# A change to a kernel

A Trainium2 kernel in raw Bass. Each change is traced through the code before it is run; then its result is given, and at the end why.

## The inputs

From the reference program:

~~~python
kernel_name = 'mk_decoder_preln_d2_seqx_r4_db0a2b'
~~~

The reference program's inputs, by name, type and shape:

~~~text
x: float32 [16, 112, 256]
ctx_1024: float32 [16, 375, 256]
mask_Bx1xSxS2_if1: int32 [16, 1, 112, 375]
mask_Bx1xSxS2_bk0: bool [16, 1, 112, 375]
L0_attn_qkv_w: float32 [3072, 256]
L0_attn_z_w: float32 [1024, 256]
L0_attn_b_w: float32 [8, 256]
L0_attn_a_w: float32 [8, 256]
L0_attn_conv_w: float32 [3072, 1, 4]
L0_attn_dt_bias: float32 [8]
L0_attn_A_log: float32 [8]
L0_attn_norm_w: float32 [128]
L0_attn_out_w: float32 [256, 1024]
L0_xattn_Wv: float32 [256, 256]
L0_xattn_Wk: float32 [256, 256]
L0_xattn_Wq: float32 [256, 256]
L0_xattn_Wo: float32 [256, 256]
L0_xattn_bo: float32 [256]
L0_ffn_gate_w: float32 [8, 256]
L0_ffn_gate_b: float32 [8]
L0_ffn_expert_w: float32 [8, 256, 256]
L0_ffn_expert_b: float32 [8, 256]
L1_attn_Wq: float32 [256, 256]
L1_attn_Wk: float32 [256, 256]
L1_attn_Wv: float32 [256, 256]
L1_xattn_Wq: float32 [256, 256]
L1_xattn_bq: float32 [256]
L1_xattn_Wk: float32 [256, 256]
L1_xattn_bk: float32 [256]
L1_xattn_Wv: float32 [256, 256]
L1_xattn_bv: float32 [256]
L1_xattn_Wo: float32 [256, 256]
L1_xattn_bo: float32 [256]
L1_ffn_w1_w: float32 [1024, 256]
L1_ffn_w1_s: float32 [1024]
L1_ffn_w2_w: float32 [1024, 256]
L1_ffn_w2_s: float32 [1024]
L1_ffn_h1_w: float32 [1024, 1024]
L1_ffn_h1_s: float32 [1024]
L1_ffn_h2_w: float32 [1024, 1024]
L1_ffn_h2_s: float32 [1024]
L1_ffn_w3_w: float32 [256, 1024]
L1_ffn_w3_s: float32 [256]
~~~

## The kernel

This version passes the check below. Parts that the changes do not touch are left out, as marked.

~~~python
from contextlib import ExitStack
import numpy as np
import concourse.bass as bass
from concourse import mybir
F32 = mybir.dt.float32
BF16 = mybir.dt.bfloat16
I32 = mybir.dt.int32
U8 = mybir.dt.uint8
ACT = mybir.ActivationFunctionType
ALU = mybir.AluOpType
AXX = mybir.AxisListType.X
B, T, D = 16, 112, 256
S2 = 375
KD = D // 128
G = 4
GT = G * T
NG = B // G
# ... lines 18 to 26 left out
BLOCK = 14
PAIR = 2 * BLOCK
PAIRS = T // PAIR
HALF = BLOCK // 2
FAR = 2 * PAIR
AHEAD = 8
RINGS = 9
UNITS = HEADS * NG
LN_GDN, LN_MOE, LN_ATTN, LN_FFN = 0, 4, 8, 12
SIGNALS = """
const kq_w0 kq_w1 vz_w0 vz_w1 w_gdn w_x0 w_moe w_attn w_x1 w_ffn x_in0 x_in1 x_in2 x_in3 c_ident c_ba c_gdn setup_dve setup_act setup_pool out_done hidden_w0 hidden_w1
# ... lines 38 to 44 stand in the diff
logits route ex gateT_ps gateT bias bias_x expert moe_x
qk q_sb kk_sb v_ps v_sb A_S A_soft A_P A_PT_ps A_PT A_PV attn_x
w12 silu h0 h12 gelu y_ps y ffn_x
"""
def nth(unit, per, n=0):
    return unit * per + n + 1
class Box:
    pass
def p3(ap):
    return ap.rearrange("p (g t) -> p g t", g=G)
# ... lines 55 to 60 left out
def memory(nc, ctx):
# ... lines 62 to 66 left out
    k.before = sb("before", [T, T])
    k.upto = sb("upto", [T, T])
    k.minus_strict = sb("minus_strict", [T, T])
# ... lines 70 to 105 left out
    k.xT = sb("xT", [128, KD, GT])
    k.big_a = sb("big_a", [128, HT, GT])
    k.big_b = sb("big_b", [128, HT, GT])
    k.silu = sb("silu", [128, 2, GT])
    k.small = sb("small", [T, 16, G * EXPERTS])
    k.soft = sb("soft", [T, G, T])
    k.soft_max = sb("soft_max", [T, 4, G])
    k.ps = ctx.enter_context(nc.psum_tensor("ps", [128, 8, 512], F32))
    late = k.hw[1][:, :, :].rearrange("p a b -> p (a b)")
    late1 = k.hw[0][:, :, :].rearrange("p a b -> p (a b)")
    k.gdn_xT = late[:, 0:NG * KD * GT].rearrange("p (g k t) -> p g k t", g=NG, k=KD)
    spare = late[0:T, NG * KD * GT:]
    k.W0, k.W = (spare[:, n * G * DK:(n + 1) * G * DK] for n in range(2))
    k.On = k.xn[:, 0:2, :].rearrange("p a b -> p (a b)")
    k.beta_decay = k.small[:, 0:8, :].rearrange("p a b -> p (a b)").rearrange("p (n h g j) -> p n h g j", n=2, g=NG, j=G)
# ... lines 121 to 126 stand in the diff
    k.oT = k.big_b[:, 4, :]
    k.sz = [k.big_b[:, 5, :], k.big_b[:, 6, :]]
    k.NT = k.big_a[0:T, 4, :]
    k.N2 = k.big_b[0:T, 7, :]
    k.MM = k.big_a[0:T, 6, :]
    k.NI, k.TI = (k.big_a[:, 0, n * BLOCK * BLOCK:(n + 1) * BLOCK * BLOCK] for n in range(2))
    k.tri_tmp = k.big_a[:, 7, :]
    later = k.expert_w[:, :, :].rearrange("p a b -> p (a b)")
    k.DT = [spare[:, 2 * G * DK + n * B * T:2 * G * DK + (n + 1) * B * T].rearrange("p (s t) -> p s t", s=B) for n in range(2)]
# ... lines 136 to 145 stand in the diff
    k.kq_w, k.vz_w = ([w[:, p, :].rearrange("p (n k c) -> p n k c", n=2, k=KD) for p in range(2)] for w in (kq_w, vz_w))
    k.nd = nc.dram_tensor("blocks", (2, B, PAIRS, PAIR, PAIR), F32).ap()
    k.td, k.tn = (nc.dram_tensor(n, (2, 2, B, PAIRS, BLOCK, BLOCK), F32).ap() for n in ("inverses_t", "inverses"))
    k.on_d = nc.dram_tensor("joined", (2, B, PAIRS, BLOCK, BLOCK), F32).ap()
    k.ot_d = nc.dram_tensor("joined_t", (2, 2, B, PAIRS, BLOCK, HALF), F32).ap()
    taken = [0, 0]
    def room(n, where, dt=F32, parts=128):
        words = n if dt == F32 or dt == I32 else (n + 1) // 2
        words += words % 2
# ... lines 155 to 179 left out
    k.gateT = k.big_a[0:EXPERTS, 0, :]
    k.moe_xT = [k.big_a[:, 5:7, :], k.big_a[:, 1:3, :]]
    k.v_attn = k.big_a[0:T, 0:3, :].rearrange("p a b -> p (a b)")[:, 0:G * D].rearrange("p (g d) -> p g d", g=G)
    k.PTs = k.big_a[0:T, 4, :]
# ... lines 184 to 191 left out
        ins = dve.bn_stats(k.stats[:, j, :], k.x[:, first + j, :])
# ... lines 193 to 195 left out
        ins = dve.bn_aggr(k.mean_var[:, j, :], k.stats[:, j, :])
# ... lines 197 to 199 left out
def ln_dve_scale(dve, k, s, n, first):
    dve.wait_ge(s["ln_rstd"], n + 1)
    for j in range(G):
        ins = dve.tensor_scalar(k.xn[:, j, :], k.x[:, first + j, :], k.mean_var[:, j, 0:1], k.rstd[:, j:j + 1],
                                ALU.subtract, ALU.mult)
# ... lines 205 to 214 left out
        ins = pe.transpose(k.ps[:, bank, j * T:(j + 1) * T], k.xn[:, j, c * 128:(c + 1) * 128], k.ident[0:T, 0:T])
    ins.then_inc(s["lnT"], 1)
def ln_copy(eng, k, s, n, c, bank, dst, done):
    eng.wait_ge(s["lnT"], nth(n, KD, c))
    if done == "lnT_act":
        eng.activation(dst, k.ps[:, bank, 0:GT], ACT.Copy).then_inc(s[done], 1)
    else:
        eng.tensor_copy(dst, k.ps[:, bank, 0:GT]).then_inc(s[done], 1)
BATCH = 2 * G
def start_tiles(k):
    flat = k.silu[0:T, :, :].rearrange("p a b -> p (a b)")
    n = 2 * BATCH * HEADS
    gates = [flat[:, i * n:(i + 1) * n].rearrange("p (b s h) -> p b s h", b=2, s=BATCH) for i in range(4)]
    mean_var = flat[:, 4 * n:4 * n + 2 * B].rearrange("p (s c) -> p s c", c=2)
    var = flat[:, 4 * n + 2 * B:4 * n + 3 * B]
    rstd = flat[:, 4 * n + 3 * B:4 * n + 4 * B]
    stats = flat[:, 4 * n + 4 * B:4 * n + 10 * B].rearrange("p (s c) -> p s c", c=6)
    return gates, mean_var, var, rstd, stats
def start_xn(k, g):
# ... lines 234 to 240 stand in the diff
    gates, mean_var, var, rstd, stats = start_tiles(k)
    dve.wait_ge(s[f"x_in{g}"], 16)
    for q in range(G * g, G * g + G):
        ins = dve.bn_stats(stats[:, q, :], k.x[:, q, :])
    ins.then_inc(s["ln"], 1)
    dve.wait_ge(s["ln"], nth(g, 3, 0))
    for q in range(G * g, G * g + G):
        ins = dve.bn_aggr(mean_var[:, q, :], stats[:, q, :])
    ins.then_inc(s["ln"], 1)
# ... lines 250 to 252 left out
def start_dve_scale(dve, k, s, g):
    gates, mean_var, var, rstd, stats = start_tiles(k)
# ... lines 255 to 257 left out
    for j in range(G):
        q = G * g + j
        ins = dve.tensor_scalar(start_xn(k, g)[:, j, :], k.x[:, q, :], mean_var[:, q, 0:1], rstd[:, q:q + 1],
                                ALU.subtract, ALU.mult)
    ins.then_inc(s["xn"], 1)
def start_dve_gate_in(dve, k, s, b):
    (y, t1, t2, bb), _, _, _, _ = start_tiles(k)
    dve.wait_ge(s["ba_t"], 2 * b + 2)
    if b == 0:
        dve.wait_ge(s["c_ba"], 48)
    for g in (2 * b, 2 * b + 1):
        ba = k.ps[0:T, gate_bank(g), GT:GT + G * 16].rearrange("p (g c) -> p g c", g=G)
        at = slice(G * (g % 2), G * (g % 2) + G)
        dve.tensor_tensor(y[:, b, at, :], ba[:, :, HEADS:], k.dt_bias[:, :].unsqueeze(1).to_broadcast([T, G, HEADS]), ALU.add)
        ins = dve.tensor_copy(bb[:, b, at, :], ba[:, :, 0:HEADS])
    ins.then_inc(s["ba_in"], 1)
def start_dve_gate_out(dve, k, s, b):
# ... lines 275 to 278 left out
    dve.tensor_scalar(bb[:, b], bb[:, b], 1.0, None, ALU.add).then_inc(s["gates"], 1)
    dve.wait_ge(s["gates"], nth(b, 4, 0))
    dve.reciprocal(t1[:, b], bb[:, b]).then_inc(s["gates"], 1)
    dve.wait_ge(s["gates"], nth(b, 4, 1))
    dve.tensor_copy(k.gate_rows[:, 0, :, at], t1[:, b].rearrange("p s h -> p h s")).then_inc(s["gates"], 1)
    dve.wait_ge(s["setup_act"], 1)
    dve.scalar_tensor_tensor(k.gate_rows[:, 1, :, at], t2[:, b].rearrange("p s h -> p h s"), -1.0,
                             k.decay[:, :].unsqueeze(2).to_broadcast([T, HEADS, BATCH]), ALU.mult, ALU.mult).then_inc(s["gates"], 1)
def start_pool_root(pool, k, s, g):
    gates, mean_var, var, rstd, stats = start_tiles(k)
    at = slice(G * g, G * g + G)
    pool.wait_ge(s["ln"], nth(g, 3, 2))
    pool.tensor_tensor(rstd[:, at], var[:, at], k.minus_half[:, :], ALU.pow).then_inc(s["ln_rstd"], 1)
# ... lines 292 to 299 stand in the diff
        ins.then_inc(s["lnT"], 1)
def start_pe_gates(pe, k, s, g):
    if g == 0:
        pe.wait_ge(s["c_ba"], 48)
    pe.wait_ge(s["lnT_act"], g + 1)
    pe.wait_ge(s["lnT_dve"], g + 1)
    for c in range(KD):
        ins = pe.matmul(k.ps[0:16, gate_bank(g), 0:GT], k.ba_w[:, c, :], k.gdn_xT[:, g, c, :], start=(c == 0), stop=(c == KD - 1))
    ins.then_inc(s["ba"], 1)
def start_pe_tokens(pe, k, s, g):
    pe.wait_ge(s["ba_sb"], g + 1)
    for j in range(G):
        ins = pe.transpose(k.ps[0:T, gate_bank(g), GT + j * 16:GT + (j + 1) * 16], k.gate_cols[g % 2][:, PER_SEQ[j]], k.ident[0:16, 0:16])
    ins.then_inc(s["ba_t"], 1)
def start_act_copy(act, k, s, g):
    for c, done in enumerate(("lnT_act", "lnT_dve")):
        act.wait_ge(s["lnT"], nth(g, KD, c))
        act.activation(k.gdn_xT[:, g, c, :], k.ps[:, turn_banks(g)[c], 0:GT], ACT.Copy).then_inc(s[done], 1)
def start_act_gates(act, k, s, g):
    act.wait_ge(s["ba"], g + 1)
    if g >= 2:
        act.wait_ge(s["ba_t"], g - 1)
    act.activation(k.gate_cols[g % 2], k.ps[0:16, gate_bank(g), 0:GT], ACT.Copy).then_inc(s["ba_sb"], 1)
# ... lines 323 to 331 left out
PER_SEQ = [slice(j * T, (j + 1) * T) for j in range(G)]
K_, Q_, V_, Z_ = 1, 0, 0, 1
def is_unit(u):
    return 0 <= u < UNITS
def head_due(u, left):
    return (u + left) // NG if is_unit(u + left) and (u + left) % NG == 0 else None
def key_banks(a):
    return ((2, 1), (0, 7))[a % 2 if a < AHEAD else 0]
def key_tiles(k, a):
    n = a % 2 if a < AHEAD else 0
    return k.kT[n], k.qT[n]
def invert_row(dve, k, s, h, t):
    first = (2 * (BLOCK - 1) + 1) * h + 2 * (t - 1)
    if t == 1:
        dve.wait_ge(s["ni_in"], 32 * (h + 1))
        if h:
            dve.wait_ge(s["td_w"], 32 * h)
    if first:
        dve.wait_ge(s["tri"], first)
    NI = k.NI.rearrange("p (m t) -> p t m", m=BLOCK)[:, t, 0:t]
    TI = k.TI.rearrange("p (c m) -> p c m", c=BLOCK)
    tmp = k.tri_tmp[:, 0:t * t].rearrange("p (c m) -> p c m", c=t)
    dve.tensor_tensor(tmp, NI.unsqueeze(1).to_broadcast([128, t, t]), TI[:, 0:t, 0:t], ALU.mult).then_inc(s["tri"], 1)
    dve.wait_ge(s["tri"], first + 1)
    dve.tensor_reduce(TI[:, 0:t, t], tmp, AXX, ALU.add).then_inc(s["tri"], 1)
def rows_first(dve, k, s, h):
    dve.wait_ge(s["tri"], (2 * (BLOCK - 1) + 1) * (h + 1) - 1)
    dve.tensor_copy(k.TIn.rearrange("p (t c) -> p t c", t=BLOCK),
                    k.TI.rearrange("p (c t) -> p t c", c=BLOCK)).then_inc(s["tri"], 1)
def join(eng, k, s, h, part):
    first = 5 * h
    tmp = k.pair_tmp.rearrange("p (t a b) -> p t a b", t=HALF, a=BLOCK)
    def halves(t):
        return t.rearrange("p (t a) -> p t a", t=HALF)
    def product(rows, cols):
        eng.tensor_tensor(tmp, halves(rows).unsqueeze(2).to_broadcast([128, HALF, BLOCK, BLOCK]),
                          cols.rearrange("p (a b) -> p a b", a=BLOCK).unsqueeze(1).to_broadcast([128, HALF, BLOCK, BLOCK]),
                          ALU.mult).then_inc(s["pair"], 1)
    if part == 0:
        eng.wait_ge(s["c_in"], 32 * (h + 1))
        eng.wait_ge(s["pair_in"], 64 * (h + 1))
        if h:
            eng.wait_ge(s["pair"], first)
        product(k.B_half, k.C_full)
    elif part == 1:
        eng.wait_ge(s["pair"], first + 1)
        eng.tensor_reduce(halves(k.Z_half), tmp, AXX, ALU.add).then_inc(s["pair"], 1)
    elif part == 2:
        eng.wait_ge(s["pair"], first + 2)
        product(k.Z_half, k.A_full)
    else:
        eng.wait_ge(s["pair"], first + 3)
        if h:
            eng.wait_ge(s["off_w"], 48 * h)
        eng.tensor_reduce(halves(k.E_half), tmp, AXX, ALU.add).then_inc(s["pair"], 1)
        eng.wait_ge(s["pair"], first + 4)
        eng.tensor_copy(k.Et_half.rearrange("p (s t) -> p s t", s=BLOCK),
                        k.E_half.rearrange("p (t s) -> p s t", t=HALF)).then_inc(s["pair"], 1)
def gdn_pe(pe, k, s):
    ps = k.ps
    def project(w, c_in, bank, done):
        for c in range(KD):
            ins = pe.matmul(ps[:, bank, 0:GT], w[:, c, :], c_in[:, c, :], start=(c == 0), stop=(c == KD - 1))
        ins.then_inc(s[done], 1)
    def keys(a, slot):
        h, g = a // NG, a % NG
        k_bank, q_bank = key_banks(a)
        kT, qT = key_tiles(k, a)
        earlier = a if a >= AHEAD else a - 1
        if slot == 0:
            pe.wait_ge(s[f"kq_w{h % 2}"], 16 * (h // 2 + 1))
            if earlier > 0:
                pe.wait_ge(s["N0"], earlier)
            project(k.kq_w[h % 2][:, K_], k.gdn_xT[:, g], k_bank, "proj_kq")
        elif slot == 2:
            if a == 1:
                pe.wait_ge(s["ba_in"], 1)
            if earlier > 0:
                pe.wait_ge(s["QG"], earlier)
            project(k.kq_w[h % 2][:, Q_], k.gdn_xT[:, g], q_bank, "proj_kq")
        elif slot == 4:
            pe.wait_ge(s["conv_kq"], nth(a, 6, 2))
            for c in PER_SEQ:
                ins = pe.matmul(ps[0:T, k_bank, c], kT[:, c], kT[:, c], start=True, stop=True)
            ins.then_inc(s["kk"], 1)
        elif slot == 3:
            pe.wait_ge(s["cum"], a + 1)
            if a:
                pe.wait_ge(s["gamma"], a)
            else:
                pe.wait_ge(s["ba_in"], 1)
            if a > AHEAD:
                pe.wait_ge(s["On"], a - AHEAD)
            for j, c in enumerate(PER_SEQ):
                ins = pe.matmul(ps[0:T, 6, c], k.soft[:, j, :], k.upto[:, :], start=True, stop=True)
            ins.then_inc(s["logG"], 1)
        elif slot == 10:
            pe.wait_ge(s["conv_kq"], nth(a, 6, 5))
            for c in PER_SEQ:
                ins = pe.matmul(ps[0:T, q_bank, c], kT[:, c], qT[:, c], start=True, stop=True)
            ins.then_inc(s["kq"], 1)
    def values(f, slot):
        h, g = f // NG, f % NG
        if slot == 6:
            pe.wait_ge(s[f"vz_w{h % 2}"], 16 * (h // 2 + 1))
# ... lines 437 to 440 left out
            project(k.vz_w[h % 2][:, V_], k.gdn_xT[:, g], 3, "proj_vz")
        elif slot == 8:
            if f >= 2:
                pe.wait_ge(s["gdn_x"], f - 1)
            project(k.vz_w[h % 2][:, Z_], k.gdn_xT[:, g], 4, "proj_vz")
        elif slot == 13:
            pe.wait_ge(s["conv_v"], nth(f, 3, 2))
            for j, c in enumerate(PER_SEQ):
                ins = pe.transpose(ps[0:T, 3, j * DK:(j + 1) * DK], k.vT[:, c], k.ident[:, :])
            ins.then_inc(s["vtok"], 1)
    def times(lhsT, rhs):
        for j in range(G):
            ins = pe.matmul(ps[0:T, 7, j * DK:(j + 1) * DK], lhsT(j), rhs[:, j * DK:(j + 1) * DK], start=True, stop=True)
        ins.then_inc(s["PW"], 1)
    def solve(u, slot):
        h, g = u // NG, u % NG
        if slot == 0:
            pe.wait_ge(s["N0"], u + 1)
            pe.wait_ge(s[f"dt_in{h % 2}"], 448 * (h // 2 + 1))
            if u:
                pe.wait_ge(s["M2"], u)
            for j, c in enumerate(PER_SEQ):
                ins = pe.matmul(ps[0:T, 5, c], k.Dn[h % 2][:, g * G + j, :], k.N0[u % RINGS][:, c], start=True, stop=True)
            ins.then_inc(s["Mt_ps"], 1)
        elif slot == 2:
            pe.wait_ge(s["Mt"], u + 1)
            if u >= 2:
                pe.wait_ge(s["gdn_x"], u - 1)
            for c in PER_SEQ:
                ins = pe.transpose(ps[0:T, 0, c], k.NT[:, c], k.ident[0:T, 0:T])
            ins.then_inc(s["nat_ps"], 1)
        elif slot == 3:
            pe.wait_ge(s["W0"], u + 1)
            if u:
                pe.wait_ge(s["Wd"], u)
            times(lambda j: k.NT[:, PER_SEQ[j]], k.W0)
        elif slot == 5:
            pe.wait_ge(s["nat"], u + 1)
# ... lines 479 to 481 left out
            ins.then_inc(s["M2_ps"], 1)
        elif slot == 7:
            pe.wait_ge(s["M2"], u + 1)
            pe.wait_ge(s["W"], u + 1)
            times(lambda j: k.N2[:, PER_SEQ[j]], k.W)
        elif slot == 9:
            pe.wait_ge(s["W2"], u + 1)
            times(lambda j: k.DT[h % 2][:, g * G + j, :], k.W)
    def out_of(u):
        pe.wait_ge(s["Wd"], u + 1)
        pe.wait_ge(s["QG"], u + 1)
        pe.wait_ge(s["gamma"], min(u + AHEAD + 1, UNITS))
        if u:
            pe.wait_ge(s["On"], u)
        for j, c in enumerate(PER_SEQ):
            ins = pe.matmul(ps[0:T, 6, j * DK:(j + 1) * DK], k.QG[u % RINGS][:, c], k.W[:, j * DK:(j + 1) * DK],
                            start=True, stop=True)
        ins.then_inc(s["O"], 1)
    def tail(u, slot):
        if slot == 2:
            pe.wait_ge(s["On"], u + 1)
            pe.wait_ge(s["sz"], min(u + 2, UNITS))
            for j in range(G):
                ins = pe.transpose(ps[:, 4, j * T:(j + 1) * T], k.On[:, j * DK:(j + 1) * DK], k.ident[0:T, 0:T])
            ins.then_inc(s["oT"], 1)
        elif slot == 4:
            pe.wait_ge(s["gated"], u + 1)
            pe.wait_ge(s["nat"], min(u + 2, UNITS))
            for j in range(G):
                ins = pe.matmul(ps[0:T, (0, 4)[j // 2], (j % 2) * D:(j % 2 + 1) * D], k.oT[:, j * T:(j + 1) * T],
# ... lines 512 to 532 stand in the diff
            elif a < AHEAD:
                keys(a, slot)
    for slot in range(14):
        values(0, slot)
    for u in range(UNITS):
        for slot in range(14):
            solve(u, slot)
            if is_unit(u + AHEAD):
                keys(u + AHEAD, slot)
            if is_unit(u + 1):
                values(u + 1, slot)
            if is_unit(u - 1):
# ... lines 545 to 547 left out
    for slot in range(4):
        tail(UNITS - 1, slot)
    cross_head_pe(pe, k, s, 0, 1)
    for slot in (4, 5):
        tail(UNITS - 1, slot)
def gdn_act(act, k, s):
    ps = k.ps
    def keys(a, slot):
        h = a // NG
        k_bank, q_bank = key_banks(a)
        kT, qT = key_tiles(k, a)
        if slot == 0:
            act.wait_ge(s["proj_kq"], 2 * a + 1)
            act.activation(kT, ps[:, k_bank, 0:GT], ACT.Copy, scale=k.taps[:, h, 1, TAPS - 1:TAPS]).then_inc(s["tap_kq"], 1)
        elif slot == 2:
            act.wait_ge(s["proj_kq"], 2 * a + 2)
            act.activation(qT, ps[:, q_bank, 0:GT], ACT.Copy, scale=k.taps[:, h, 0, TAPS - 1:TAPS]).then_inc(s["tap_kq"], 1)
        elif slot == 3:
            act.wait_ge(s["logG"], a + 1)
            if a:
                act.wait_ge(s["gam"], 2 * a)
            act.activation(k.gamma, ps[0:T, 6, 0:GT], ACT.Exp).then_inc(s["gamma"], 1)
    def values(f, slot):
        h = f // NG
        if slot == 6:
            act.wait_ge(s["proj_vz"], 2 * f + 1)
            act.activation(k.vT, ps[:, 3, 0:GT], ACT.Copy, scale=k.taps[:, h, 2, TAPS - 1:TAPS]).then_inc(s["tap_v"], 1)
        elif slot == 8:
            act.wait_ge(s["proj_vz"], 2 * f + 2)
            act.activation(k.zT, ps[:, 4, 0:GT], ACT.Tanh, scale=0.5).then_inc(s["tanh"], 1)
        elif slot == 13:
            act.wait_ge(s["vtok"], f + 1)
            if f:
                act.wait_ge(s["W"], f)
            act.activation(k.W0, ps[0:T, 3, 0:G * DK], ACT.Copy).then_inc(s["W0"], 1)
    def solve(u, slot):
        if slot == 2:
            act.wait_ge(s["nat_ps"], u + 1)
            if u:
                act.wait_ge(s["M2_ps"], u)
            act.activation(k.MM, ps[0:T, 0, 0:GT], ACT.Copy).then_inc(s["nat"], 1)
        elif slot == 5:
            act.wait_ge(s["M2_ps"], u + 1)
            if u:
                act.wait_ge(s["PW"], 3 * u - 1)
            act.activation(p3(k.N2)[0:FAR, :, FAR:], ps[0:FAR, 5, 0:G * FAR].rearrange("p (g t) -> p g t", g=G),
                           ACT.Copy).then_inc(s["M2"], 1)
        elif slot == 7:
            act.wait_ge(s["PW"], 3 * u + 2)
            act.activation(k.W, ps[0:T, 7, 0:G * DK], ACT.Copy).then_inc(s["W2"], 1)
        elif slot == 9:
            act.wait_ge(s["PW"], 3 * u + 3)
            act.activation(k.W, ps[0:T, 7, 0:G * DK], ACT.Copy).then_inc(s["Wd"], 1)
    def squares(u):
        act.wait_ge(s["O"], u + 1)
        for j in range(G):
            ins = act.activation(k.On[:, j * DK:(j + 1) * DK], ps[0:T, 6, j * DK:(j + 1) * DK], ACT.Square,
                                 accum_out=k.var_eps[:, j:j + 1])
# ... lines 606 to 624 stand in the diff
    for slot in range(14):
        values(0, slot)
    for u in range(UNITS):
        if u:
            squares(u - 1)
        for slot in range(14):
            solve(u, slot)
            if is_unit(u + AHEAD):
                keys(u + AHEAD, slot)
            if is_unit(u + 1):
                values(u + 1, slot)
    squares(UNITS - 1)
    cross_head_act(act, k, s, 0)
def gdn_dve(dve, k, s):
    ps = k.ps
    def other_taps(h, n, bank, dst, tapped, done, at):
        dve.wait_ge(s[tapped[0]], tapped[1])
        for i in range(1, TAPS):
            dve.scalar_tensor_tensor(p3(dst)[:, :, i:], p3(ps[:, bank, 0:GT])[:, :, 0:T - i],
                                     k.taps[:, h, n, TAPS - 1 - i:TAPS - i], p3(dst)[:, :, i:], ALU.mult, ALU.add).then_inc(s[done], 1)
# ... lines 645 to 651 stand in the diff
            other_taps(h, 1, k_bank, kT, ("tap_kq", 2 * a + 1), "conv_kq", 6 * a)
        elif slot == 3:
            other_taps(h, 0, q_bank, qT, ("tap_kq", 2 * a + 2), "conv_kq", 6 * a + 3)
        elif slot == 4:
            dve.wait_ge(s["kk"], a + 1)
            dve.wait_ge(s["gam"], nth(a, 2, 0))
            if a >= RINGS:
# ... lines 659 to 677 stand in the diff
            other_taps(h, 2, 3, k.vT, ("tap_v", f + 1), "conv_v", 3 * f)
        elif slot == 9:
            dve.wait_ge(s["tanh"], f + 1)
            dve.scalar_tensor_tensor(k.sz[f % 2], k.zT, 1.0, ps[:, 4, 0:GT], ALU.add, ALU.mult).then_inc(s["sz"], 1)
    def solve(u, slot):
        if slot == 0:
            dve.wait_ge(s["Mt_ps"], u + 1)
            if u:
                dve.wait_ge(s["M2_ps"], u)
            dve.tensor_tensor(p3(k.NT), p3(ps[0:T, 5, 0:GT]), k.off_blocks[:, :].unsqueeze(1).to_broadcast([T, G, T]),
                              ALU.mult).then_inc(s["Mt"], 1)
        elif slot == 3:
            dve.wait_ge(s["PW"], 3 * u + 1)
            if u:
                dve.wait_ge(s["O"], u)
            dve.tensor_tensor(k.W, k.W0, ps[0:T, 7, 0:G * DK], ALU.add).then_inc(s["W"], 1)
    def tail(u, slot):
        g = u % NG
        if slot == 1:
            dve.wait_ge(s["squares"], u + 1)
            dve.tensor_scalar(k.var_eps[:, :], k.var_eps[:, :], 1.0 / DK, 1e-6, ALU.mult, ALU.add).then_inc(s["o_var"], 1)
        elif slot == 2:
            dve.wait_ge(s["o_rstd"], u + 1)
            dve.tensor_tensor(four(k.On), four(ps[0:T, 6, 0:G * DK]), k.rstd[:, :].unsqueeze(2).to_broadcast([T, G, DK]),
                              ALU.mult).then_inc(s["On"], 1)
        elif slot == 3:
            dve.wait_ge(s["oT"], u + 1)
            if u == 0:
                dve.wait_ge(s["setup_dve"], 1)
            dve.scalar_tensor_tensor(k.oT, ps[:, 4, 0:GT], k.norm_w[:, 0:1], k.sz[u % 2], ALU.mult, ALU.mult).then_inc(s["gated"], 1)
        elif slot == 5:
# ... lines 709 to 712 left out
            ins.then_inc(s["gdn_x"], 1)
    early, late = {6: (1, 2, 3, 4), 11: (5, 6, 7, 8)}, {1: (9, 10), 6: (11, 12, 13)}
    def rows(h, ts):
        for t in ts:
            invert_row(dve, k, s, h, t)
        if ts and ts[-1] == BLOCK - 1:
            rows_first(dve, k, s, h)
    start_dve_stats(dve, k, s, 0)
    for g in range(1, NG):
# ... lines 722 to 736 stand in the diff
            elif a < AHEAD:
                keys(a, slot)
        if a == 2:
            dve.tensor_scalar(k.norm_w[:, :], k.norm_w[:, :], 0.5, None, ALU.mult).then_inc(s["setup_dve"], 1)
            dve.tensor_copy(p3(k.N2), k.ident[0:T, 0:T].unsqueeze(1).to_broadcast([T, G, T])).then_inc(s["n2_eye"], 1)
        if a == NG + 1:
            rows(0, range(1, BLOCK))
        elif a == NG + 2:
            for part in range(4):
                join(dve, k, s, 0, part)
    for slot in range(14):
        values(0, slot)
    for u in range(UNITS):
        h4, h3, h2 = head_due(u, 4), head_due(u, 3), head_due(u, 2)
        for slot in range(14):
            if is_unit(u - 1):
                tail(u - 1, slot)
            solve(u, slot)
            if is_unit(u + AHEAD):
                keys(u + AHEAD, slot)
            if is_unit(u + 1):
# ... lines 758 to 765 left out
    cross_head_dve(dve, k, s, 0, 1)
    for slot in range(6):
        tail(UNITS - 1, slot)
def gdn_pool(pool, k, s):
    def sums(a):
        h, g = a // NG, a % NG
        if a < NG:
            pool.wait_ge(s["gates"], 4 * (a // 2 + 1))
        if a:
# ... lines 775 to 799 stand in the diff
            sums(u + AHEAD)
        if u:
            root(u - 1)
        if h2 is not None:
            join(pool, k, s, h2, 0)
        if is_unit(u + AHEAD):
# ... lines 806 to 811 stand in the diff
    def diagonal(unit):
        h, g = unit // NG, unit % NG
        if unit % NG == 0 and h >= 2:
            sp.wait_ge(s["ni_in"], 32 * (h - 1))
            sp.wait_ge(s["c_in"], 32 * (h - 1))
        sp.wait_ge(s["N0"], unit + 1)
        for p in range(PAIRS):
            at = slice(p * PAIR, (p + 1) * PAIR)
            sp.dma_start(k.nd[h % 2, g * G:(g + 1) * G, p].rearrange("s j t -> j s t"),
                         p3(k.N0[unit % RINGS])[at, :, at]).then_inc(s[f"nd_w{h % 2}"], 16)
    def half(tile, e):
        return tile[e * B * PAIRS:(e + 1) * B * PAIRS, :]
    def square(tile):
        return tile.rearrange("q (a b) -> q a b", b=BLOCK)
    def pairs(dram):
        return dram.rearrange("s p a b -> (s p) a b")
    FIRST, SECOND = slice(0, BLOCK), slice(BLOCK, PAIR)
    def gather(h):
        sp.wait_ge(s[f"nd_w{h % 2}"], 256 * (h // 2 + 1))
        if h:
            sp.wait_ge(s["tri"], (2 * (BLOCK - 1) + 1) * h)
            sp.wait_ge(s["pair"], 5 * h)
        for e, at in enumerate((FIRST, SECOND)):
            sp.dma_start(square(half(k.NI, e)), pairs(k.nd[h % 2, :, :, at, at])).then_inc(s["ni_in"], 16)
        for e in range(2):
            sp.dma_start(square(half(k.C_full, e)), pairs(k.nd[h % 2, :, :, FIRST, SECOND])).then_inc(s["c_in"], 16)
    def exchange(h):
        sp.wait_ge(s["tri"], (2 * (BLOCK - 1) + 1) * (h + 1))
        if h >= 2:
            sp.wait_ge(s[f"dt_in{h % 2}"], 448 * (h // 2))
        for dram, tile in ((k.td, k.TI), (k.tn, k.TIn)):
            sp.dma_start(dram[h % 2].rearrange("e s p a b -> (e s p) (a b)"), tile).then_inc(s["td_w"], 16)
        sp.wait_ge(s["td_w"], 32 * (h + 1))
        if h:
            sp.wait_ge(s["pair"], 5 * h)
        for e in range(2):
            sp.dma_start(square(half(k.B_half, e)), pairs(k.tn[h % 2, 1, :, :, e * HALF:(e + 1) * HALF])).then_inc(s["pair_in"], 16)
            sp.dma_start(square(half(k.A_full, e)), pairs(k.td[h % 2, 0])).then_inc(s["pair_in"], 16)
        sp.wait_ge(s["zeros"], 4)
        if h >= 2:
            sp.wait_ge(s["PW"], 3 * NG * (h - 1))
        for tile, dram in ((k.Dn, k.tn), (k.DT, k.td)):
            for b in range(T // BLOCK):
                at = slice(b * BLOCK, (b + 1) * BLOCK)
                sp.dma_start(tile[h % 2][at, :, at], dram[h % 2, b % 2, :, b // 2].rearrange("s a b -> a s b")).then_inc(s[f"dt_in{h % 2}"], 16)
    def joined(h):
        sp.wait_ge(s["pair"], 5 * (h + 1))
        for e in range(2):
            sp.dma_start(pairs(k.on_d[h % 2, :, :, e * HALF:(e + 1) * HALF]), square(half(k.E_half, e))).then_inc(s["off_w"], 16)
        sp.dma_start(k.ot_d[h % 2].rearrange("e s p a b -> (e s p) (a b)"), k.Et_half).then_inc(s["off_w"], 16)
    def spread(h):
        sp.wait_ge(s["off_w"], 48 * (h + 1))
        for p in range(PAIRS):
            first, second = (slice(p * PAIR + e * BLOCK, p * PAIR + (e + 1) * BLOCK) for e in range(2))
            sp.dma_start(k.Dn[h % 2][second, :, first], k.on_d[h % 2, :, p].rearrange("s a b -> a s b")).then_inc(s[f"dt_in{h % 2}"], 16)
        for p in range(PAIRS):
            first = slice(p * PAIR, p * PAIR + BLOCK)
            for e in range(2):
                cols = slice(first.stop + e * HALF, first.stop + (e + 1) * HALF)
                sp.dma_start(k.DT[h % 2][first, :, cols], k.ot_d[h % 2, e, :, p].rearrange("s a b -> a s b")).then_inc(s[f"dt_in{h % 2}"], 16)
    def weights(name, h):
        sp.dma_start(k.kq_w[h % 2] if name == "kq" else k.vz_w[h % 2], a[f"{name}_w"][h]).then_inc(s[f"{name}_w{h % 2}"], 16)
    weights("kq", 1)
    weights("vz", 1)
    for u in range(-AHEAD, UNITS):
        unit = u + AHEAD
# ... lines 878 to 880 left out
        if is_unit(unit):
# ... lines 882 to 888 left out
        if is_unit(f) and f % NG == 0 and 1 <= f // NG < HEADS - 1:
# ... lines 890 to 910 left out
def cross_in_sp(sp, k, s, a, l, seq):
    n = l * B + seq
    sp.dma_start(k.ctx[n % 2], a["ctxT"][seq]).then_inc(s[f"ctx{n % 2}"], 16)
    if n >= 2:
        sp.wait_ge(s["mask"], n - 1)
    sp.dma_start(k.mask_raw[l][n % 2], a[f"mask{l}"][seq]).then_inc(s[f"mask_in{n % 2}"], 16)
def cross_sp(sp, k, s, a, l):
    base = l * B
    if l == 0:
# ... lines 920 to 922 left out
        sp.wait_ge(s["O"], UNITS)
# ... lines 924 to 930 left out
    ps, w, n = k.ps, k.xw[l], l * B
# ... lines 932 to 990 left out
def cross_head_dve(dve, k, s, l, part):
    if part == 0 and l == 0:
        dve.wait_ge(s["const"], 64)
        dve.wait_ge(s["w_x0"], 80)
        dve.wait_ge(s["gdn_x"], UNITS - NG + 1)
        cross_norm_dve(dve, k, s, 0, 0, 0)
        dve.wait_ge(s["Mt_ps"], UNITS)
# ... lines 998 to 1003 left out
    elif part == 0:
# ... lines 1005 to 1007 left out
        for m in range(KD):
            for z in range(2):
                at = slice(2 * m + z, 2 * m + z + 1)
                dve.tensor_scalar(k.k_bias[:, at], k.xb_col[:, 1, m:m + 1], k.k_keep[:, z:z + 1], k.k_keep[:, 2 + z:3 + z],
                                  ALU.mult, ALU.add)
# ... lines 1013 to 1018 left out
def cross_norm_dve(dve, k, s, l, seq, part):
# ... lines 1020 to 1028 left out
    else:
# ... lines 1030 to 1032 left out
        dve.tensor_scalar(k.c_xn, k.x[:, seq, :], k.mean_var[:, 0, 0:1], k.c_rstd[:, :], ALU.subtract, ALU.mult).then_inc(s["c_xn"], 1)
# ... lines 1034 to 1037 left out
def cross_pe(pe, k, s, l):
    ps, w, base = k.ps, k.xw[l], l * B
# ... lines 1040 to 1064 left out
    def turned(seq, q):
# ... lines 1066 to 1093 left out
    def keys(seq, m):
        n = base + seq
        if m and seq:
            pe.wait_ge(s["mask_T"], 2 * n + 2)
            if seq >= 2:
                pe.wait_ge(s["onT"], n - 1)
        elif not m:
            pe.wait_ge(s[f"ctx{n % 2}"], 16 * (n // 2 + 1))
            pe.wait_ge(s["qz"], n + 1)
            pe.wait_ge(s["V"], 2 * n + 1)
            if seq >= 2:
                pe.wait_ge(s["on"], n - 1)
            mask_turn(n, (0,), S2)
        for c in range(KD):
            ins = pe.matmul(ps[:, 7, 0:S2], w["k"][:, c, m * 128:(m + 1) * 128], k.ctx[n % 2][:, c, :],
                            start=(c == 0), stop=(c == KD - 1))
        ins.then_inc(s["k_proj"], 1)
# ... lines 1111 to 1145 left out
    def output_turn(seq):
# ... lines 1147 to 1151 left out
        elif is_sequence(seq + 1):
            pe.wait_ge(s["V"], 2 * n + 4)
            if l == 0:
                pe.wait_ge(s["lnT_act"], LN_MOE + 1)
            else:
                pe.wait_ge(s["lnT_dve"], LN_FFN + 1)
# ... lines 1158 to 1162 left out
    def output_back(seq):
        n = base + seq
        pe.wait_ge(s["on"], n + 1)
        if seq == B - 2:
            pe.wait_ge(s["lnT_dve"], (LN_MOE + 1, LN_FFN + KD)[l])
# ... lines 1168 to 1219 left out
    if l == 0:
        pe.wait_ge(s["gdn_x"], UNITS)
    else:
        pe.wait_ge(s["attn_x"], NG)
    for step in range((B + 1) * QUADS + 1):
        seq, q = quad_at(step)
        before, b_q = quad_at(step - 1)
# ... lines 1227 to 1245 left out
        elif l and (seq, q) == (B, 1):
            pe.wait_ge(s["w_ffn"], 64)
            pe.wait_ge(s["lnT_dve"], LN_FFN + KD)
        if l and step in range(B * QUADS + 1, B * QUADS + 1 + BEGUN_FFN):
            ffn_pe_gate(pe, k, s, 0, step - B * QUADS - 1)
def cross_act(act, k, s, l):
    ps, base = k.ps, l * B
# ... lines 1253 to 1299 left out
    for step in range((B + 1) * QUADS + 1):
        seq, q = quad_at(step)
        before, b_q = quad_at(step - 1)
# ... lines 1303 to 1307 left out
        elif q == 2:
            if is_sequence(seq - 1):
# ... lines 1310 to 1312 left out
                act.activation(k.oa, ps[:, 6, 0:GT], ACT.Copy).then_inc(s["oa"], 1)
# ... lines 1314 to 1335 left out
def cross_dve(dve, k, s, l):
    ps, base = k.ps, l * B
    def maximum(seq, q, r):
        n = base + seq
        Q = 4 * n + q
        if q == 0 and r == 0:
            dve.wait_ge(s["mask"], n + 1)
# ... lines 1343 to 1365 left out
    def mask_rows(seq):
        n = base + seq
        dve.wait_ge(s["mask"], n + 1)
# ... lines 1369 to 1373 left out
    def normalize(seq):
# ... lines 1375 to 1381 left out
        dve.tensor_tensor(heads_of(k.on), o_ps[:, :, 0:XD], k.inv.unsqueeze(2).to_broadcast([T, XH, XD]),
                          ALU.mult).then_inc(s["on"], 1)
# ... lines 1384 to 1391 left out
        before, b_q = quad_at(step - 1)
# ... lines 1393 to 1447 left out
def cross_pool(pool, k, s, l):
    base = l * B
    def weights(seq, q, r):
# ... lines 1451 to 1456 left out
        pool.tensor_tensor(P.bitcast(I32), P.bitcast(I32), k.mask_I[n % 2], ALU.mult).then_inc(s["weights"], 1)
    def mask(seq):
# ... lines 1459 to 1462 left out
        pool.tensor_scalar(k.mask_add[n % 2], k.mask_raw[l][n % 2], 0.0, NEG, ALU.is_equal, ALU.mult).then_inc(s["mask"], 1)
# ... lines 1464 to 1470 left out
        before, b_q = quad_at(step - 1)
# ... lines 1472 to 1489 left out
def gating_pe(pe, k, s, g, piece):
    ps, xT = k.ps, k.moe_xT[g % 2]
    if piece == 3:
        ln_pe(pe, k, s, LN_MOE + g, 6)
    elif piece == 4:
        pe.wait_ge(s["lnT_act"], LN_MOE + g + 1)
        pe.wait_ge(s["lnT_dve"], LN_MOE + g + 1)
# ... lines 1497 to 1517 left out
    ps, j, e, bank = k.ps, n // 4, 2 * (n % 4), n % 4
# ... lines 1519 to 1521 left out
        ins = pe.matmul(ps[0:T, bank, :], k.moe_xT[g % 2][:, c, j * T:(j + 1) * T], k.expert_w[:, c, e * D:(e + 2) * D],
                        start=(c == 0), stop=(c == KD - 1))
# ... lines 1524 to 1535 left out
def gating_act(act, k, s, g, piece):
# ... lines 1537 to 1544 left out
    elif piece == 11:
# ... lines 1546 to 1548 left out
        act.activation(k.gateT, k.ps[0:EXPERTS, 5, 0:GT], ACT.Copy).then_inc(s["gateT"], 1)
# ... lines 1550 to 1555 left out
    ps = k.ps
# ... lines 1557 to 1605 left out
def expert_dve(dve, k, s, g, n):
    ps, j, e, bank = k.ps, n // 4, 2 * (n % 4), n % 4
# ... lines 1608 to 1610 left out
    for q in range(2):
        if 32 * g + 2 * n + q:
            dve.wait_ge(s["moe_x"], 32 * g + 2 * n + q)
        dve.scalar_tensor_tensor(xs, ps[0:T, bank, q * D:(q + 1) * D], small_tile(k, GATES[g % 2])[:, j, e + q:e + q + 1], xs,
                                 ALU.mult, ALU.add).then_inc(s["moe_x"], 1)
# ... lines 1616 to 1631 left out
def attention_pe(pe, k, s):
    ps, qk = k.ps, k.big_b
    def project_qk(g):
        pe.wait_ge(s["lnT_act"], LN_ATTN + g + 1)
        pe.wait_ge(s["lnT_dve"], LN_ATTN + g + 1)
# ... lines 1637 to 1683 left out
def attention_act(act, k, s):
    ps, qk = k.ps, k.big_b
    def queries(g):
        for n in range(KD):
            act.wait_ge(s["qk"], nth(g, 4, n))
            act.activation(qk[:, n, :], ps[:, QK_BANKS[n], 0:GT], ACT.Copy, scale=1.0 / 16).then_inc(s["q_sb"], 1)
# ... lines 1690 to 1698 left out
    for g in range(NG):
# ... lines 1700 to 1707 left out
        act.activation(k.PTs, ps[0:T, 1, 0:GT], ACT.Copy).then_inc(s["A_PT"], 1)
# ... lines 1709 to 1711 left out
def attention_dve(dve, k, s):
    ps, qk = k.ps, k.big_b
    mx, tot = k.soft_max[:, 0, :], k.soft_max[:, 1, :]
    def keys(g):
        for n in range(KD, 2 * KD):
            dve.wait_ge(s["qk"], nth(g, 4, n))
            dve.tensor_copy(qk[:, n, :], ps[:, QK_BANKS[n], 0:GT]).then_inc(s["kk_sb"], 1)
# ... lines 1719 to 1721 left out
    for g in range(NG):
# ... lines 1723 to 1728 left out
        dve.tensor_tensor(k.soft[:, :, :], p3(ps[0:T, 0, 0:GT]),
                          k.causal_neg[:, :].unsqueeze(1).to_broadcast([T, G, T]), ALU.add).then_inc(s["A_soft"], 1)
# ... lines 1731 to 1777 left out
def ffn_act_gate(act, k, s, g, m):
# ... lines 1779 to 1781 left out
    act.activation(k.silu[:, m % 2, :], k.ps[:, 2 + m % 2, 0:GT], ACT.Silu, scale=k.hid_s[:, 0, m:m + 1]).then_inc(s["silu"], 1)
def ffn_dve_gate(dve, k, s, g, m):
    dve.wait_ge(s["silu"], nth(g, HT, m))
    dve.wait_ge(s["w12"], nth(g, 2 * HT, 2 * m + 1))
    dve.scalar_tensor_tensor(k.big_a[:, m, :], k.ps[:, 4 + m % 2, 0:GT], k.hid_s[:, 1, m:m + 1], k.silu[:, m % 2, :],
                             ALU.mult, ALU.mult).then_inc(s["h0"], 1)
def ffn_pe(pe, k, s):
    ps = k.ps
    layers = ((k.big_a, k.big_b), (k.big_b, k.big_a))
    for g in range(NG):
        if g:
            pe.wait_ge(s["lnT_dve"], LN_FFN + KD * g + KD)
# ... lines 1794 to 1820 left out
def ffn_act(act, k, s):
    ps = k.ps
    layers = ((k.big_a, k.big_b), (k.big_b, k.big_a))
    for g in range(NG):
        for m in range(0 if g else 2, HT):
            ffn_act_gate(act, k, s, g, m)
        for n, (_, dst) in enumerate(layers):
            for m in range(HT):
                act.wait_ge(s["h12"], nth(g, 2 * HT, n * HT + m))
                act.activation(dst[:, m, :], ps[:, m % 4, 0:GT], ACT.Gelu, scale=k.hid_s[:, 2 + n, m:m + 1]).then_inc(s["gelu"], 1)
def ffn_dve(dve, k, s):
    ps = k.ps
# ... lines 1833 to 1837 left out
    for g in range(NG):
# ... lines 1839 to 1844 left out
        for n in range(2):
            dve.wait_ge(s["y_ps"], 2 * g + n + 1)
            dve.tensor_tensor(y[:, 2 * n:2 * n + 2, :], two(ps[0:T, 4 + n, :]),
                              k.w3_s[:, :].unsqueeze(1).to_broadcast([T, 2, D]), ALU.mult).then_inc(s["y"], 1)
# ... lines 1849 to 1854 left out
def sync_program(sp, k, s, a, out):
# ... lines 1856 to 1870 left out
    sp.dma_start(k.vz_w[0], a["vz_w"][0]).then_inc(s["vz_w0"], 16)
# ... lines 1872 to 1999 left out
~~~

## The check

Each version is built for the chip and then run in the instruction-level simulator with its race detector on. The run must end, and the outputs must be finite and agree with the reference within bounds. A version can fail by a data race, a semaphore race, a deadlock, NaN or inf, wrong values, a read of memory that it has not written, or a refusal by the build. The simulator fills memory that was never written with NaN and refuses most reads of bytes that still belong to an earlier tile.

## Change 1, to the kernel above

~~~diff
--- before.py
+++ after.py
@@ -38,7 +38,7 @@
 ln ln_rstd xn lnT lnT_act lnT_dve
 ba ba_sb ba_t ba_in soft_plus gates
 zeros proj_kq tap_kq conv_kq proj_vz tap_v conv_v cum kk tanh sz logG gamma gam kq N0 QG vtok W0
-nd_w0 nd_w1 ni_in c_in tri n2_eye td_w pair_in pair off_w dt_in0 dt_in1 nat_ps nat Mt_ps Mt M2_ps M2 PW W W2 Wd O squares o_var o_rstd On oT gated out gdn_x
+nd_w0 nd_w1 ni_in c_in tri n2_eye td_w pair_in pair off_w dt_in0 dt_in1 faded nat_ps nat Mt_ps Mt M2_ps M2 PW W W2 Wd O squares o_var o_rstd On oT gated out gdn_x
 ctx0 ctx1 mask_in0 mask_in1 vx_ones k_bias
 c_ln c_rstd c_xn k_proj k_sb xnT xT q_proj qz v_proj V mask mask_max mask01 mask_T_ps mask_T S max max_T qx ST
 exp weights0 weights PV oa c_oT inv on x_bias onT_ps onT o_proj c_x
@@ -121,6 +121,7 @@
     k.gate_rows = k.small[:, 0:8, :].rearrange("p a b -> p (a b)").rearrange("p (n h s) -> p n h s", n=2, h=HEADS)
     k.gate_cols = [k.big_b[0:16, n, :] for n in (3, 5)]
     k.gamma = k.big_a[0:T, 1, :]
+    k.fade_i = p3(k.big_a[0:T, 5, :])
     k.gam_s, k.gam_i = p3(k.big_a[0:T, 2, :]), p3(k.big_a[0:T, 3, :])
     k.qT, k.kT = ([k.big_b[:, n, :] for n in pair] for pair in ((0, 6), (1, 4)))
     k.vT, k.zT = (k.big_b[:, n, :] for n in (2, 3))
@@ -136,10 +137,11 @@
     k.Dn = [later[0:T, n * B * T:(n + 1) * B * T].rearrange("p (s t) -> p s t", s=B) for n in range(2)]
     at, pieces = 0, []
     for n in (HALF * BLOCK, BLOCK * BLOCK, BLOCK * BLOCK, HALF * BLOCK, HALF * BLOCK, HALF * BLOCK, BLOCK * BLOCK,
-              HALF * BLOCK * BLOCK, 4 * KD * 128):
+              HALF * BLOCK * BLOCK, 4 * KD * 128, GT):
         pieces.append(k.w12[:, :, :, :].rearrange("p a b c -> p (a b c)")[:, at:at + n])
         at += n
-    k.B_half, k.A_full, k.C_full, k.Z_half, k.E_half, k.Et_half, k.TIn, k.pair_tmp, vz_w = pieces
+    k.B_half, k.A_full, k.C_full, k.Z_half, k.E_half, k.Et_half, k.TIn, k.pair_tmp, vz_w, fade = pieces
+    k.fade_s = p3(fade[0:T, :])
     k.N0 = [late1[0:T, n * GT:(n + 1) * GT] for n in range(RINGS)]
     k.QG = [late1[0:T, (RINGS + n) * GT:(RINGS + n + 1) * GT] for n in range(RINGS)]
     vz_w = vz_w.rearrange("p (n c) -> p n c", n=2)
@@ -234,7 +236,7 @@
     other = k.big_a[0:T, 2:5, :].rearrange("p a b -> p (a b)")[:, 0:G * D]
     return other.rearrange("p (g d) -> p g d", g=G) if g % 2 else k.xn
 def turn_banks(g):
-    return ((3, 4), (5, 0))[g % 2]
+    return (5, 0) if g == 1 else (3, 4)
 def gate_bank(g):
     return (6, 7, 3, 4)[g]
 def start_dve_stats(dve, k, s, g):
@@ -292,8 +294,8 @@
 def start_pe_turn(pe, k, s, g):
     pe.wait_ge(s["xn"], g + 1)
     if g >= 2:
-        pe.wait_ge(s["lnT_act"], g - 1)
-        pe.wait_ge(s["lnT_dve"], g - 1)
+        pe.wait_ge(s["lnT_act"], (1, 3)[g - 2])
+        pe.wait_ge(s["lnT_dve"], (1, 3)[g - 2])
     for c in range(KD):
         for j in range(G):
             ins = pe.transpose(k.ps[:, turn_banks(g)[c], j * T:(j + 1) * T], start_xn(k, g)[:, j, c * 128:(c + 1) * 128], k.ident[0:T, 0:T])
@@ -512,21 +514,33 @@
                                 k.gdn_out_w[:, u // NG, :], start=True, stop=True)
             ins.then_inc(s["out"], 1)
     pe.wait_ge(s["c_ident"], 16)
-    for g in (0, 1):
-        start_pe_turn(pe, k, s, g)
-        start_pe_gates(pe, k, s, g)
+    start_pe_turn(pe, k, s, 0)
+    start_pe_gates(pe, k, s, 0)
+    start_pe_turn(pe, k, s, 1)
     keys(0, 0)
+    start_pe_turn(pe, k, s, 2)
+    start_pe_gates(pe, k, s, 1)
+    keys(0, 2)
     start_pe_tokens(pe, k, s, 0)
     start_pe_tokens(pe, k, s, 1)
-    keys(0, 2)
-    for g in (2, 3):
-        start_pe_turn(pe, k, s, g)
-        start_pe_gates(pe, k, s, g)
+    start_pe_turn(pe, k, s, 3)
+    keys(1, 0)
+    keys(0, 4)
+    start_pe_gates(pe, k, s, 2)
     pe.wait_ge(s["c_gdn"], 112)
     keys(0, 3)
+    keys(1, 2)
+    start_pe_gates(pe, k, s, 3)
     start_pe_tokens(pe, k, s, 2)
     start_pe_tokens(pe, k, s, 3)
-    for a in range(1, AHEAD + 1):
+    keys(1, 3)
+    keys(0, 10)
+    keys(1, 4)
+    keys(2, 0)
+    keys(1, 10)
+    keys(2, 2)
+    keys(2, 3)
+    for a in range(3, AHEAD + 1):
         for slot in (4, 0, 3, 10, 2):
             if slot in (4, 10):
                 keys(a - 1, slot)
@@ -606,19 +620,27 @@
         ins.then_inc(s["squares"], 1)
     act.wait_ge(s["c_ba"], 48)
     act.activation(k.decay[:, :], k.decay[:, :], ACT.Exp).then_inc(s["setup_act"], 1)
-    for g in (0, 1):
-        start_act_copy(act, k, s, g)
-        start_act_gates(act, k, s, g)
+    start_act_copy(act, k, s, 0)
+    start_act_gates(act, k, s, 0)
+    start_act_copy(act, k, s, 1)
     act.wait_ge(s["c_gdn"], 112)
     keys(0, 0)
+    start_act_copy(act, k, s, 2)
+    start_act_gates(act, k, s, 1)
+    keys(0, 2)
     start_act_soft_plus(act, k, s, 0)
-    keys(0, 2)
-    for g in (2, 3):
-        start_act_copy(act, k, s, g)
-        start_act_gates(act, k, s, g)
+    keys(1, 0)
+    start_act_copy(act, k, s, 3)
+    start_act_gates(act, k, s, 2)
     keys(0, 3)
+    keys(1, 2)
+    start_act_gates(act, k, s, 3)
+    keys(1, 3)
+    keys(2, 0)
     start_act_soft_plus(act, k, s, 1)
-    for a in range(1, AHEAD):
+    keys(2, 2)
+    keys(2, 3)
+    for a in range(3, AHEAD):
         for slot in (0, 3, 2):
             keys(a, slot)
     act.wait_ge(s["n2_eye"], 1)
@@ -645,7 +667,7 @@
             if i < TAPS - 1:
                 dve.wait_ge(s[done], at + i)
     def keys(a, slot):
-        h, g = a // NG, a % NG
+        h = a // NG
         k_bank, q_bank = key_banks(a)
         kT, qT = key_tiles(k, a)
         if slot == 2:
@@ -659,19 +681,13 @@
                 dve.wait_ge(s["Mt_ps"], a - RINGS + 1)
                 old = (a - RINGS) // NG
                 dve.wait_ge(s[f"nd_w{old % 2}"], 256 * (old // 2 + 1))
-            for j, c in enumerate(PER_SEQ):
-                ins = dve.scalar_tensor_tensor(k.N0[a % RINGS][:, c], ps[0:T, k_bank, c], k.beta_decay[:, 0, h, g, j:j + 1],
-                                               k.gam_s[:, j, :], ALU.mult, ALU.mult)
-            ins.then_inc(s["N0"], 1)
+            dve.tensor_tensor(p3(k.N0[a % RINGS]), p3(ps[0:T, k_bank, 0:GT]), k.gam_s, ALU.mult).then_inc(s["N0"], 1)
         elif slot == 10:
             dve.wait_ge(s["kq"], a + 1)
             dve.wait_ge(s["gam"], nth(a, 2, 1))
             if a >= RINGS:
                 dve.wait_ge(s["O"], a - RINGS + 1)
-            for j, c in enumerate(PER_SEQ):
-                ins = dve.scalar_tensor_tensor(k.QG[a % RINGS][:, c], ps[0:T, q_bank, c], k.beta_decay[:, 0, h, g, j:j + 1],
-                                               k.gam_i[:, j, :], ALU.mult, ALU.mult)
-            ins.then_inc(s["QG"], 1)
+            dve.tensor_tensor(p3(k.QG[a % RINGS]), p3(ps[0:T, q_bank, 0:GT]), k.gam_i, ALU.mult).then_inc(s["QG"], 1)
     def values(f, slot):
         h = f // NG
         if slot == 7:
@@ -722,15 +738,16 @@
         start_dve_stats(dve, k, s, g)
         start_dve_scale(dve, k, s, g - 1)
     start_dve_scale(dve, k, s, NG - 1)
-    start_dve_gate_in(dve, k, s, 0)
     dve.wait_ge(s["c_gdn"], 112)
     keys(0, 2)
+    start_dve_gate_in(dve, k, s, 0)
+    keys(0, 3)
     start_dve_gate_out(dve, k, s, 0)
-    keys(0, 3)
-    start_dve_gate_in(dve, k, s, 1)
     for a in range(1, AHEAD + 1):
         for slot in (2, 4, 3, 10):
-            if a == 1 and slot == 10:
+            if a == 2 and slot == 2:
+                start_dve_gate_in(dve, k, s, 1)
+            elif a == 2 and slot == 4:
                 start_dve_gate_out(dve, k, s, 1)
             if slot in (4, 10):
                 keys(a - 1, slot)
@@ -775,25 +792,37 @@
             pool.wait_ge(s["logG"], a)
         pool.tensor_tensor(k.soft[:, :, :], k.before[:, :].unsqueeze(1).to_broadcast([T, G, T]),
                            k.beta_decay[:, 1, h, g, :].unsqueeze(2).to_broadcast([T, G, T]), ALU.mult).then_inc(s["cum"], 1)
+    def fades(a):
+        h, g = a // NG, a % NG
+        if a < NG:
+            pool.wait_ge(s["gates"], 4 * (a // 2 + 1))
+        if a:
+            pool.wait_ge(s["gam"], 2 * a)
+        beta = k.beta_decay[:, 0, h, g, :].unsqueeze(2).to_broadcast([T, G, T])
+        for tile, mask in ((k.fade_s, k.minus_strict), (k.fade_i, k.upto)):
+            pool.tensor_tensor(tile, mask[:, :].unsqueeze(1).to_broadcast([T, G, T]), beta, ALU.mult).then_inc(s["faded"], 1)
     def gammas(a):
         pool.wait_ge(s["gamma"], a + 1)
+        pool.wait_ge(s["faded"], 2 * a + 2)
         if a:
             pool.wait_ge(s["N0"], a)
             pool.wait_ge(s["QG"], a)
-        pool.tensor_tensor(k.gam_s, p3(k.gamma), k.minus_strict[:, :].unsqueeze(1).to_broadcast([T, G, T]), ALU.mult).then_inc(s["gam"], 1)
-        pool.tensor_tensor(k.gam_i, p3(k.gamma), k.upto[:, :].unsqueeze(1).to_broadcast([T, G, T]), ALU.mult).then_inc(s["gam"], 1)
+        pool.tensor_tensor(k.gam_s, p3(k.gamma), k.fade_s, ALU.mult).then_inc(s["gam"], 1)
+        pool.tensor_tensor(k.gam_i, p3(k.gamma), k.fade_i, ALU.mult).then_inc(s["gam"], 1)
     def root(u):
         pool.wait_ge(s["o_var"], u + 1)
         pool.tensor_tensor(k.rstd[:, :], k.var_eps[:, :], k.minus_half[:, :], ALU.pow).then_inc(s["o_rstd"], 1)
     for g in range(NG):
         start_pool_root(pool, k, s, g)
-    for tile in (k.DT[0], k.DT[1], k.Dn[0], k.Dn[1]):
-        pool.memset(tile, 0.0).then_inc(s["zeros"], 1)
     pool.wait_ge(s["c_gdn"], 112)
     sums(0)
+    fades(0)
     for a in range(AHEAD):
         sums(a + 1)
         gammas(a)
+        fades(a + 1)
+        if a < 4:
+            pool.memset((k.DT[0], k.DT[1], k.Dn[0], k.Dn[1])[a], 0.0).then_inc(s["zeros"], 1)
     for u in range(UNITS):
         h2 = head_due(u, 2)
         if u and is_unit(u + AHEAD):
@@ -806,6 +835,8 @@
             gammas(u + AHEAD)
         if h2 is not None:
             join(pool, k, s, h2, 2)
+        if is_unit(u + AHEAD + 1):
+            fades(u + AHEAD + 1)
     cross_norm_pool(pool, k, s, 0, 0)
     root(UNITS - 1)
 def gdn_sp(sp, k, s, a):
~~~

### Trace

1. Hunks, in order.
- SIGNALS gains `faded`.
- `k.fade_i` is placed on `big_a[0:T, 5]`.
- A tenth piece, `GT` words of `w12`, becomes `k.fade_s`.
- `turn_banks(2)` stays (3,4). `turn_banks(3)` moves from (5,0) to (3,4).
- `start_pe_turn` waits for `lnT_act`/`lnT_dve` at (1,3) for g = 2, 3.
- The PE start section is reordered: banks 0-7, `keys(1,*)`, `keys(2,0)`, `keys(2,2)` and `keys(2,3)` hoisted.
- The ACT start section is reordered in the same way.
- DVE `keys` slots 4 and 10 become one `tensor_tensor` each. `g` is dropped.
- DVE start: `start_dve_gate_in/out` move.
- Pool gains `fades`, `gammas` multiplies by the fades, the zero memsets move into the loop, and `fades(u + AHEAD + 1)` is added.

2. Fade arithmetic. The old `N0` was ps * beta * (gamma * minus_strict). The new one is ps * (gamma * (minus_strict * beta)), and likewise `QG` with `upto`. The values match up to rounding. Each DVE op has one PSUM input and one SBUF input, which is legal, and Pool touches only SBUF. Shapes are [T, G, T] throughout.

3. Fade hazards. `gammas(a)` waits `faded` at 2a+2, the count after `fades(0..a)`. `fades(a+1)` waits `gam` at 2a+2, so both reads of the old fades have completed before the overwrite. That closes read-after-write and write-after-read across Q7 cores too. `fades` reads beta only after `gates` reaches 4(a//2+1) for a < 4. For a >= 4, `gates` = 8 was seen by the same queue at `sums(2)`.

4. Places. `start_xn` for odd groups uses `big_a` rows 2-4, so row 5 is free of it, and the printed aliases in row 5 (`moe_xT`) are later. The pieces sum to 98+196+196+98+98+98+196+1372+1024+448 = 3824 words. The shape of `w12` is left out, so the fit cannot be confirmed. Growth is 448 words inside an existing tensor.

5. Could the reorder deadlock? `proj_kq` increments in the order (0,0),(0,2),(1,0),(1,2),(2,0),(2,2), and ACT takes 1..6 in that order. `gate_in(0)` waits `ba_t` 2, and PE gives it after `ba_sb` 2, which ACT `gates(1)` provides before `keys(0,2)`. PE `keys(0,3)` waits `cum` 1, which needs `gates` 4 from `gate_out(0)`. DVE reaches that after `keys(0,3)` with `tap_kq` 2, which is available. PE `keys(2,0)` waits `N0` 1, which is DVE's a=1 slot 4, needing `kk` 1 (issued earlier) and `gam` 1. PE `keys(2,2)` waits `QG` 1, needing `kq` 1 from `keys(0,10)`, issued earlier. Pool `sums(2)` waits `gates` 8. DVE runs `gate_out(1)` at a=2 slot 4, before `keys(1,4)` asks for `gam` 3, and ACT `soft_plus(1)` follows only `keys(2,0)`. No cycle shows. The inner lines of `start_act_soft_plus` are left out.

6. Banks 5 and 0. `turn(1)` writes (5,0). `keys(1,0)` projects into bank 0 with `earlier` = 0, so it has no `N0` wait of its own. However `gates(1)` earlier on PE waits `lnT_act` and `lnT_dve` at 2, so ACT has read both banks.

7. Banks 6 and 7. `keys(0,3)` writes bank 6 after `ba_in` 1. `keys(1,2)` writes bank 7 after `if a == 1: pe.wait_ge(s["ba_in"], 1)`. `gate_in(0)` reads groups 0 and 1 (banks 6 and 7) before giving that increment, so both are closed.

8. Banks 3 and 4, first reuse. `turn(2)` waits both counts at 1: ACT's copy 0 has read bank 3 (`lnT_act`) and bank 4 (`lnT_dve`). `turn(3)` waits both at 3: copy 2 has read both. Closed.

9. Bank 3, second reuse. `gate_bank(2)` is still 3. Is group 2's gate matmul ordered after ACT's read of `turn(3)` in bank 3? PE runs `turn(3)`, `keys(1,0)`, `keys(0,4)`, `start_pe_gates(2)`. The last waits `lnT_act` >= 3 and `lnT_dve` >= 3, because it asks for g + 1. Both were already satisfied at `turn(3)`. ACT's copy of group 3 from bank 3 raises `lnT_act` to 4, and nobody on PE has asked for 4 by then.

10. Could something between them supply the order indirectly? `keys(1,0)` for a=1 waits `kq_w0` at 16 only. `keys(0,4)` waits `conv_kq` at 3. DVE's `keys(0,2)` produces that after `tap_kq` 1, which ACT raises in `keys(0,0)`, before even copy 2. ACT must then pass `gates(1)`, `keys(0,2)`, `soft_plus(0)` and `keys(1,0)` (waiting `proj_kq` 3) before `start_act_copy(3)`. Nothing on this path makes PE wait for the copy.

11. Consequence. `pe.matmul(k.ps[0:16, gate_bank(2), 0:GT], ...)` writes partitions 0-15, columns 0-447 of bank 3. `act.activation(k.gdn_xT[:, 3, 0, :], k.ps[:, 3, 0:GT])` reads all 128 partitions of the same columns, unordered. The bank and quadrant coincide; the Trainium skill's PSUM page says such pairs on two engines raise a collision and are not arbitrated. If PE goes first, group 3's first 16 features become gate logits. Before the change `turn(3)` used (5,0), so bank 3 was free once count 3 was met.

12. Remaining places. `gates(3)` in bank 4 waits `lnT_dve` 4, which covers copy 3's read of bank 4. `tokens(2)` and `tokens(3)` wait `ba_sb`, behind the ACT reads. The memsets still give `zeros` 4 in total, in a < 4, before SP needs them; their tiles lie in regions apart from `gdn_xT`.

13. Weighing. Fades, counts and the other bank reuses close. The unordered pair in bank 3, between PE's `gates(2)` and ACT's copy of group 3, exists on every schedule and comes in the start section. Wrong values would follow later, but the race detector should report first. The forecast is a data race.

Verdict before the run: it fails with a data race (chance of passing: 4 in 100).

### Result

The version failed with a data race.

~~~text
PsumBankConflict: PSUM bank conflict (core 0): Activation READ(ps) and the earlier PE WRITE(ps) both use PSUM bank 3, partitions 0-31, and nothing orders them: the earlier instruction is PE instruction #56 and engine Activation is only synchronized with PE instructions through #50.
Prior Instruction I-921 :  PE Matmult out=[dt.float32@ps_set+1536:[[4096, 16], [1, 448]]] in=[dt.float32@h2_w_set+2240:[[8192, 128], [1, 448]], dt.float32@ba_w_set+16:[[32, 128], [1, 16]]] start_tensor_calc=False stop_tensor_calc=True tile_size=(128, 32) tile_position=(0, 0)  update:S[s_ba]++1
Current Instruction I-12125 : ACT Activation wait:S[s_lnT]>=7 out=[dt.float32@h2_w_set+2688:[[8192, 128], [1, 448]]] in=[dt.float32@ps_set+1536:[[4096, 128], [1, 448]], 0, 1, 0] func=ActivationFunctionType.Copy  update:S[s_lnT_act]++1
~~~

## Trying a fix

Step 9 found this fault: I-921 is `start_pe_gates(2)`, raising `s_ba`; I-12125 is `start_act_copy(3)` for c = 0, waiting for `s_lnT` 7. Bank 3 needs `lnT_act` 4 before that matmul. A wait there keeps the banks and the reordering.

~~~diff
--- before.py
+++ after.py
@@ -304,5 +304,5 @@
     if g == 0:
         pe.wait_ge(s["c_ba"], 48)
-    pe.wait_ge(s["lnT_act"], g + 1)
+    pe.wait_ge(s["lnT_act"], 4 if g == 2 else g + 1)
     pe.wait_ge(s["lnT_dve"], g + 1)
     for c in range(KD):
~~~

The fourth `lnT_act` comes from the bank 3 read, so the matmul can no longer meet it. The new risk is a deadlock, but copy 3 needs only `turn(3)`, `keys(1, 0)` and the first two token turns, all earlier on PE. `gates(3)` already asks for 4 of both counts. What remains is a fault that the first one hid, in left-out lines or in the size of `w12`; a pass is likely. Chance of passing: 86 in 100.

The patched version passed the check.

The pass confirms that a count of 4 orders the gate matmul behind ACT's read; the patched version was not run on a chip. It cures the fault by raising the count of one existing wait; PE, and what follows in its queue, is held there until ACT has read bank 3. The forecast's "copy 3 needs only" is false: ACT's queue first has `act.wait_ge(s["c_gdn"], 112)`, `keys(0, 2)` and `start_act_soft_plus(act, k, s, 0)`, whose inner lines are left out.

## Why change 1 failed

The deciding rule, from the Trainium skill's PSUM page, is that two engines on one bank and quadrant need ordering. Before the change, turn 3 used banks 5 and 0, so count 3 freed bank 3. The results on a chip could be wrong (not run): an overlap raises a collision, and a matmul landing first overwrites partitions 0-15 before ACT reads them.

The trace in hindsight. The forecast was right, by the real cause; steps 9 to 11 decided it. One side remark is false. Step 5 says "ACT `soft_plus(1)` follows only `keys(2,0)`"; ACT's queue also has `keys(1, 3)`, waiting for `logG` at 2 and `gam` at 2, and `start_act_gates(act, k, s, 3)` in front of it. Neither closes a cycle. Step 4 left the fit in `w12` open and step 5 left the inner lines of `start_act_soft_plus` open; the patched version's pass settles both for the check.

To carry over. When a change moves a PSUM tile to another bank or reorders its users, check for each later writer of that bank that its waits, directly or through another engine, cover the newest reader that comes before it there, not only the reader that the old order left last.
